# A change to a kernel

A Trainium2 kernel in raw Bass. Each change is traced through the code before it is run; then its result is given, and at the end why.

## The inputs

From the reference program:

~~~python
kernel_name = 'mk_xattn_seq_d2_seqx_r4_8c29da'
~~~

The reference program's inputs, by name, type and shape:

~~~text
x: float32 [2, 512, 320]
ctx_768: float32 [2, 1024, 192]
L0_xattn_w_q: float32 [320, 320]
L0_xattn_w_k: float32 [192, 320]
L0_xattn_w_v: float32 [192, 320]
L0_xattn_w_k_dis: float32 [192, 320]
L0_xattn_w_v_dis: float32 [192, 320]
L0_xattn_w_out: float32 [320, 320]
L0_xattn_b_out: float32 [320]
L1_xattn_Wq: float32 [320, 320]
L1_xattn_Wk: float32 [192, 320]
L1_xattn_Wv: float32 [192, 320]
L1_xattn_Wo: float32 [320, 320]
L1_xattn_bo: float32 [320]
~~~

## The kernel

This version passes the check below. Parts that the changes do not touch are left out, as marked.

~~~python
import concourse.bass as bass
import numpy as np
from concourse import mybir
from contextlib import ExitStack
ALU = mybir.AluOpType
ACT = mybir.ActivationFunctionType
AX = mybir.AxisListType
F32 = mybir.dt.float32
BF16 = mybir.dt.bfloat16
F32R = mybir.dt.float32r
def two_layer_cross_attention(nc, x, ctx_768, w_q0, w_k0, w_v0, w_kd0, w_vd0, w_out0, b_out0,
                              w_q1, w_k1, w_v1, w_o1, b_o1, out):
    B, SQ, DM = x.shape
    SK, DC = ctx_768.shape[1:]
    P = 128
    NT = B * SQ // P
    TB = NT // B
    NKT = SK // P
    H0, D0, NS, TOK = 8, 40, 3, 16
    SETS = (0, SK - TOK, TOK)
    KEY0 = NS * TOK
    COL0 = H0 * KEY0
    H1, D1, GH = 20, 16, 4
    GW = GH * D1
    GB = H1 // GH
    NG = B * GB
    CH = [(0, 128), (128, 128), (256, 64)]
    CC = [(0, 128), (128, 64)]
    HC = [(0, 3), (3, 3), (6, 2)]
    NPAIR = [(0, 0), (0, 1), (0, 2), (1, 0), (1, 1), (2, 0)]
    STK = len(NPAIR) * D1
    PB = 3
    BUF = 3
    LEAD = 12
    UNITS = GH * TB * 2
    MAX_BANK = [[0, 1, 0], [1, 0, 7, 1], [0, 7, 1, 0, 7], [1, 0, 7, 1], [0, 7, 1, 0], [1, 0, 1], [0, 1, 7, 0, 1], [7, 0, 1, 7]]
    PLACE = [sum(len(m) for m in MAX_BANK[:kt]) for kt in range(NKT)]
    KT_LEAD = PLACE.index(UNITS - LEAD)
    BANK_AT = sum(MAX_BANK, [])
    assert len(BANK_AT) == UNITS
    FREED_BY = []
    for at in range(UNITS):
        FREED_BY.append(next(d for d in range(1, UNITS + 1) if BANK_AT[at - d] == BANK_AT[at]))
    TAIL_BANK = (0, 1, 3, 4)
    k_parts = nc.dram_tensor("k_parts", [3, B * DM, SK], BF16, kind="Internal").ap()
    q_parts = nc.dram_tensor("q_parts", [3, B * DM, SQ], BF16, kind="Internal").ap()
    with ExitStack() as ctx:
        def sb(name, shape, dt=F32):
            return ctx.enter_context(nc.sbuf_tensor(name, shape, dt))
        def passing(*tensors):
            with ExitStack() as place:
                return [place.enter_context(nc.sbuf_tensor(name, shape, F32)) for name, shape in tensors]
        def sem(name):
            return ctx.enter_context(nc.semaphore(name))
        ident_f = sb("ident_f", [P, P])
        ident_b = sb("ident_b", [P, P], BF16)
        xs = sb("xs", [P, NT, DM])
        (cs,) = passing(("cs", [P, B * NKT, DC]))
        xTl, wq1l = passing(("xTl", [P, 2, B * SQ]), ("wq1l", [P, 3, DM]))
# ... lines 60 to 83 left out
        U = sb("U", [P, B, 3, DM])
        d0 = sb("d0", [P, 3, COL0])
        max0 = sb("max0", [P, 2, H0 * NS])
        sum0 = sb("sum0", [P, 2, H0 * NS])
        rec0 = sb("rec0", [P, 2, H0 * NS])
        (wo1,) = passing(("wo1", [P, 3, DM]))
        parts = sb("parts", [P, PB, 3, 512], BF16)
        rest = sb("rest", [P, 2, 512])
        x0Tl, wq0h, wq0l = passing(("x0Tl", [P, 2, B * SQ]), ("wq0h", [P, 3, DM]), ("wq0l", [P, 3, DM]))
        _, cTl = passing(("KS_first_buffers", [P, (BUF - 1) * GH * SK // 2]), ("cTl", [P, 1, B * SK]))
        KS = sb("KS", [P, BUF, GH, SK], BF16)
        QS = sb("QS", [P, BUF, GH, SQ], BF16)
        q0T = QS[:, :, :, :].rearrange("p a b c -> p (a b c)").bitcast(F32).rearrange(
            "p (c t) -> p c t", c=3)
        V = sb("V", [P, NG, NKT, GW])
        VS = sb("VS", [P, BUF, NKT, GH, 2 * D1])
        vs = VS[:, :, :, :, :].rearrange("p a k h d -> p (a k h d)")
# ... lines 101 to 107 left out
        pT = pr[:, nk + nv:nk + nv + 2 * COL0].rearrange("p (r n) -> p r n", r=2)
        o_rec = sb("o_rec", [P, TB * GH])
        mx = sb("mx", [P, BUF, UNITS])
        neg = sb("neg", [P, TB * GH])
        neg_r = sb("neg_r", [P, TB * GH])
        one = sb("one", [P, TB * GH])
        neg_p = sb("neg_p", [P, 3, GH, TB], BF16)
        mT = sb("mT", [3 * GH, SQ], BF16)
        ps = ctx.enter_context(nc.psum_tensor("ps", [P, 8, 512], F32))
        x_in = [sem(f"x_in{b}") for b in range(B)]
        c_in = [sem(f"c_in{b}") for b in range(B)]
        wq0_in, wkv0_in, wout0_in = sem("wq0_in"), sem("wkv0_in"), sem("wout0_in")
        wq1_in, wk1_in, wv1_in, wo1_in, bias_in = sem("wq1_in"), sem("wk1_in"), sem("wv1_in"), sem("wo1_in"), sem("bias_in")
        id_step, id_ready, mask_step, mask_ready = sem("id_step"), sem("id_ready"), sem("mask_step"), sem("mask_ready")
        zero_ready, ones_ready = sem("zero_ready"), sem("ones_ready")
# ... lines 123 to 132 left out
        x1T_mm, x1T_copied, x1b_done = sem("x1T_mm"), sem("x1T_copied"), sem("x1b_done")
        cT_low, x1T_low, w_high, w_low = sem("cT_low"), sem("x1T_low"), sem("w_high"), sem("w_low")
        proj_mm, v_copied = sem("proj_mm"), sem("v_copied")
        hi_done, rest_done, mid_done, lo_done = sem("hi_done"), sem("rest_done"), sem("mid_done"), sem("lo_done")
        stored = [sem(f"stored{k}") for k in range(B * 9)]
        stack_in = [sem(f"stack_in{j}") for j in range(BUF)]
        v_staged, max_mm, max_done = sem("v_staged"), sem("max_mm"), sem("max_done")
        neg_made, neg_step, neg_done, mT_mm, turned_read, m_in = sem("neg_made"), sem("neg_step"), sem("neg_done"), sem("mT_mm"), sem("turned_read"), sem("m_in")
        s_mm, exp_done, pv_mm = sem("s_mm"), sem("exp_done"), sem("pv_mm")
        o_copied, oT_mm, o_rec_done, o_norm = sem("o_copied"), sem("oT_mm"), sem("o_rec_done"), sem("o_norm")
        fT_mm, fT_copied, fT_low, fin_mm, fin_added, out_done = sem("fT_mm"), sem("fT_copied"), sem("fT_low"), sem("fin_mm"), sem("fin_added"), sem("out_done")
# ... lines 144 to 146 left out
        STEPS = NT + 4
        k0, k1, v0 = k_units[0], k_units[1], v_units[0]
        plan = [k0[0:1] + v0[0:1], k0[1:2] + v0[1:2], k0[2:3] + v0[2:3], k0[3:4], k0[4:5], k0[5:6],
                [], [], q_units[0], v0[3:4] + k1[0:1], v0[4:5], v0[5:6]]
# ... lines 151 to 158 left out
        AHEAD_BANK = [n % 2 for n in range(done)] + [TAIL_BANK[n % len(TAIL_BANK)] for n in range(len(ahead_units) - done)]
        BANK_BEFORE = [max([m for m in range(n) if AHEAD_BANK[m] == AHEAD_BANK[n]], default=None) for n in range(len(ahead_units))]
        tail = []
# ... lines 162 to 166 left out
        TURN = 2 + next(n for n, (_, units) in enumerate(tail) if (0, UNITS - 1) in units)
        assert TURN < len(tail)
        f_tail = sum(len(step) for step in plan)
        order = [u for step in plan for u in step] + late
        split_no = {u: k for k, u in enumerate(u for u in order if u[0] != "v")}
        PROJ = (5, 6, 7)
        block = ctx.enter_context(nc.Block())
        def group_index(g):
            return g if isinstance(g, int) else g.with_bounds(min_val=0, max_val=NG - 1)
        def xT_bank(u):
            return u if u < 3 else u + 1
        def q0_bank(w):
            return (w + 3 if w < 3 else w + 6) % 4
        split_weights = [(wq0, wq0h, wq0l, 2, wq0_in), (wk1, wk1h, wk1l, 1, wk1_in), (wv1, wv1h, wv1l, 1, wv1_in), (wq1, wq1h, wq1l, 2, wq1_in),
                         (wo1, wo1h, wo1l, 2, wo1_in)]
        def products(w_cols, wh, wl, x_cols, xh, xl):
            whole = wh.shape[1] - 1
            rows = CH[2][1]
            pairs = []
            for k in range(whole):
                pairs += [(wh[:, k, w_cols], xh[:, k, x_cols]), (wh[:, k, w_cols], xl[:, k, x_cols]), (wl[:, k, w_cols], xh[:, k, x_cols])]
            pairs += [(wh[:, whole, w_cols], xh[:, whole, x_cols]), (wl[0:rows, whole, w_cols], xh[0:rows, whole, x_cols])]
            return [(a.bitcast(F32R), b.bitcast(F32R)) for a, b in pairs]
        def outputs_over_sums(g, o):
            dst = attn[:, :, bass.ds(group_index(g), 1), :].rearrange("p q o (h d) -> p q (o h) d", d=D1)
            o = o.rearrange("p (m c) -> p m c", c=2 * D1)[:, :, 0:D1].rearrange("p (q h) d -> p q h d", q=TB)
            return dst, o, o_rec[:, :].rearrange("p (q h) -> p q h", q=TB).unsqueeze(3).to_broadcast([P, TB, GH, D1])
        def load_weight(eng, dst, w, rows, s):
            whole, rest = w.shape[0] // rows, w.shape[0] % rows
            eng.dma_start(dst[0:rows, 0:whole, :], w[0:whole * rows, :].rearrange("(c p) n -> p c n", p=rows)).then_inc(s, 16)
            eng.dma_start(dst[0:rest, whole, :], w[whole * rows:, :]).then_inc(s, 16)
        @block.sync
        def _(sp):
# ... lines 200 to 209 left out
            def store(u):
                k = split_no[u]
                sp.wait_ge(lo_done, k + 1)
                r = k % PB
                if u[0] == "q":
                    r0, n = CH[u[2]]
                    dst = q_parts[:, u[1] * DM + r0:u[1] * DM + r0 + n, :].rearrange("a r n -> r a n")
                    sp.dma_start(dst, parts[0:n, r, :, :]).then_inc(stored[k], 16)
                else:
                    r0, n = CH[u[2]]
                    dst = k_parts[:, u[1] * DM + r0:u[1] * DM + r0 + n, u[3] * 512:u[3] * 512 + 512].rearrange("a r n -> r a n")
                    sp.dma_start(dst, parts[0:n, r, :, :]).then_inc(stored[k], 16)
            def load(g, j, stack, scratch, parts_of):
                for n, a in enumerate(parts_of):
                    v = scratch[a, bass.ds(group_index(g) * GW, GW), :].rearrange("(h d) n -> d h n", d=D1)
                    sp.dma_start(stack[n * D1:n * D1 + D1, j, :, :], v).then_inc(stack_in[j], 16)
            def load_k(g, j):
                load(g, j, KS, k_parts, [pk for _, pk in NPAIR])
            def load_q(g, j):
                load(g, j, QS, q_parts, [pq for pq, _ in NPAIR])
            def scratch_written(units):
                for u in units:
                    sp.wait_ge(stored[split_no[u]], 16)
            for u in k_units[0]:
                store(u)
            scratch_written(k_units[0])
            load_k(0, 0)
            load_k(1, 1)
            store(q_units[0][0])
            store(q_units[0][1])
            scratch_written(q_units[0][0:1])
            sp.wait_ge(s0_mm, NT)
            load_q(0, 0)
            for u in q_units[0][2:]:
# ... lines 244 to 248 left out
            scratch_written(q_units[0][1:] + k_units[1] + q_units[1])
            def max_rows(g, j):
                sp.wait_ge(turned_read, 2 * g if not isinstance(g, int) or g else 1)
                sp.dma_start(QS[STK:STK + 3, j, :, :], mT[:, :]).then_inc(m_in, 16)
            max_rows(0, 0)
            with sp.Fori(0, NG // BUF) as i:
                for j in range(BUF):
                    g = i * BUF + j
                    if j < BUF - 1:
                        sp.wait_ge(s_mm, g * 16 + 1)
                        load_k(g + 2, (j + 2) % BUF)
                        load_q(g + 2, (j + 2) % BUF)
                    else:
                        with sp.If(i < NG // BUF - 1):
                            sp.wait_ge(s_mm, g * 16 + 1)
                            load_k(g + 2, (j + 2) % BUF)
                            load_q(g + 2, (j + 2) % BUF)
# ... lines 266 to 271 left out
        def _(pool):
            def diagonal(m, done):
                pool.affine_select(out=m, in_=m, compare_op=ALU.not_equal, fill=1.0, base=0,
                                   pattern=[[-1, P]], channel_multiplier=1).then_inc(done, 1)
            pool.memset(ident_f[:, :], 0.0).then_inc(id_step, 1)
            pool.memset(ident_b[:, :], 0.0).then_inc(id_step, 1)
            pool.memset(mask_k[:, :], 1.0).then_inc(mask_step, 1)
            pool.wait_ge(id_step, 2)
            diagonal(ident_f[:, :], id_ready)
            diagonal(ident_b[:, :], id_ready)
            mk = mask_k[:, :].rearrange("p (h k) -> p h k", h=3)
            mv = mask_v[:, :].rearrange("p (h k) -> p h k", h=3)
            pool.wait_ge(mask_step, 1)
# ... lines 285 to 289 left out
            pool.wait_ge(mask_step, 3)
            pool.tensor_scalar(mask_v[:, :], mask_k[:, :], 0.5, None, ALU.mult).then_inc(mask_step, 1)
            pool.wait_ge(mask_step, 4)
            pool.tensor_scalar(mv[:, :, TOK:2 * TOK], mk[:, :, TOK:2 * TOK], 1.0, None, ALU.mult).then_inc(mask_ready, 1)
            pool.memset(v0bd, 0.0).then_inc(zero_ready, 1)
            pair_of_ones = float(np.array([0x3F803F80], np.uint32).view(np.float32)[0])
            pool.memset(one[:, :], 1.0).then_inc(ones_ready, 1)
            for b in range(B):
                pool.wait_ge(x_in[b], 16)
                pool.wait_ge(xT_mm, 3 * b + 3)
# ... lines 300 to 302 left out
            pool.wait_ge(w_low, 2 * len(split_weights))
            pool.memset(VS[:, :, :, :, :], 1.0).then_inc(ones_ready, 1)
            pool.wait_ge(q0_mm, 3 * B)
            pool.wait_ge(mask_ready, 1)
            pool.wait_ge(zero_ready, 1)
            pool.wait_ge(xb_done, B)
            pool.wait_ge(ones_ready, 2)
            pool.memset(KS[STK:STK + 3, 0:BUF - 1, :, :].rearrange("p a b c -> p (a b c)").bitcast(F32), pair_of_ones).then_inc(ones_ready, 1)
            pool.wait_ge(ones_ready, 3)
            def split(u):
                if u[0] == "v":
                    return
                k = split_no[u]
                n = CH[u[2]][1]
                pool.wait_ge(mid_done, k + 1)
                pool.tensor_tensor(parts[0:n, k % PB, 2, :], rest[0:n, k % 2, :], parts[0:n, k % PB, 1, :],
                                   ALU.subtract).then_inc(lo_done, 1)
            for s in range(STEPS):
                if 1 <= s <= NT:
                    t = s - 1
                    pool.wait_ge(rec0_done, t + 1)
                    e = d0[:, t % 3, :].rearrange("p (g k) -> p g k", k=TOK)
                    rb = rec0[:, t % 2, :].unsqueeze(2).to_broadcast([P, H0 * NS, TOK])
                    pool.tensor_tensor(e, e, rb, ALU.mult).then_inc(norm0_done, 1)
                for u in plan[s - 1] if s else []:
                    split(u)
                if 4 <= s < NT + 4:
                    t = s - 4
                    pool.wait_ge(x1T_mm, t + 1)
                    pool.tensor_tensor(xs[:, t, :], xs[:, t, :], bias1[:, :], ALU.add).then_inc(x1b_done, 1)
            for u in plan[-1]:
                split(u)
            def stage_v(g, j):
                src = V[:, bass.ds(group_index(g), 1), :, :].rearrange("p o k (h d) -> p (o k) h d", h=GH)
                pool.tensor_copy(VS[:, j, :, :, 0:D1], src).then_inc(v_staged, 1)
            def neg_parts(g):
                pool.wait_ge(neg_made, g + 1)
                pool.wait_ge(mT_mm, g)
                pv = [neg_p[:, a, :, :].rearrange("p h q -> p (h q)") for a in range(3)]
                pool.tensor_tensor(pv[0], neg[:, :], one[:, :], ALU.mult).then_inc(neg_step, 1)
                pool.wait_ge(neg_step, g * 3 + 1)
                pool.tensor_tensor(neg_r[:, :], neg[:, :], pv[0], ALU.subtract).then_inc(neg_step, 1)
                pool.wait_ge(neg_step, g * 3 + 2)
                pool.tensor_tensor(pv[1], neg_r[:, :], one[:, :], ALU.mult).then_inc(neg_step, 1)
                pool.wait_ge(neg_step, g * 3 + 3)
                pool.tensor_tensor(pv[2], neg_r[:, :], pv[1], ALU.subtract).then_inc(neg_done, 1)
            def divide(g):
                pool.wait_ge(o_rec_done, g + 1)
                pool.tensor_tensor(*outputs_over_sums(g, o_turned[:, :]), ALU.mult).then_inc(o_norm, 1)
            pool.wait_ge(ones_ready, 3)
            for u, _ in tail:
                split(u)
            neg_parts(0)
            pool.wait_ge(v_copied, B * NKT)
            stage_v(0, 0)
            pool.wait_ge(v_staged, 1)
            pool.memset(KS[STK:STK + 3, BUF - 1, :, :].rearrange("p b c -> p (b c)").bitcast(F32), pair_of_ones).then_inc(ones_ready, 1)
            pool.wait_ge(ones_ready, 4)
            with pool.Fori(0, NG // BUF) as i:
                for j in range(BUF):
                    g = i * BUF + j
# ... lines 364 to 373 left out
        def _(act):
# ... lines 375 to 378 left out
            def copy_q0(b, c0, c1):
                for c in range(c0, c1):
                    w = 3 * b + c
                    n = HC[c][1] * D0
                    act.wait_ge(q0_mm, w + 1)
                    act.copy(q0T[0:n, c, b * SQ:(b + 1) * SQ], ps[0:n, q0_bank(w), :]).then_inc(q0_copied, 1)
            def copy_context(v):
                qd, c = v // 2, v % 2
                n = CC[c][1]
                act.wait_ge(cT_mm, v + 1)
                act.copy(cT[0:n, c, qd * 512:qd * 512 + 512].bitcast(F32R), ps[0:n, 4 + v % 4, :]).then_inc(cT_copied, 1)
            def weight_high(w, high, low, whole, w_in):
                n = CH[2][1]
                act.wait_ge(w_in, 32)
                act.copy(high[:, 0:whole, :].bitcast(F32R), w[:, 0:whole, :]).then_inc(w_high, 1)
                act.copy(high[0:n, whole, :].bitcast(F32R), w[0:n, whole, :]).then_inc(w_high, 1)
                act.copy(high[n:2 * n, whole, :].bitcast(F32R), w[0:n, whole, :]).then_inc(w_high, 1)
            def x_transposed(b):
                for c, (_, n) in enumerate(CH):
                    act.wait_ge(xT_mm, 3 * b + c + 1)
                    act.copy(x0T[0:n, c, b * SQ:(b + 1) * SQ].bitcast(F32R), ps[0:n, xT_bank(3 * b + c), :]).then_inc(x_high, 1)
# ... lines 400 to 415 left out
            for y in range(3 * B):
                b, k = y // 3, y % 3
                act.wait_ge(u_mm, y + 1)
                act.copy(U[:, b, k, :], ps[:, 6 + y % 2, 0:DM]).then_inc(u_copied, 1)
            behind = []
            def second_part():
                while behind:
                    k, n = behind.pop(0)
                    act.wait_ge(rest_done, k + 1)
                    act.copy(parts[0:n, k % PB, 1, :], rest[0:n, k % 2, :]).then_inc(mid_done, 1)
            def take(u, f):
                if len(behind) == 2 or f >= f_tail:
                    second_part()
                act.wait_ge(proj_mm, f + 1)
                if u[0] == "v":
                    g0 = u[1] * GB
                    act.copy(V[:, g0:g0 + GB, u[2], :], ps[:, PROJ[f % 3], 0:DM].rearrange("p (g n) -> p g n", g=GB)).then_inc(v_copied, 1)
                    return
                k = split_no[u]
                n = CH[u[2]][1]
                if k >= PB:
                    act.wait_ge(stored[k - PB], 16)
                act.copy(parts[0:n, k % PB, 0, :], ps[0:n, PROJ[f % 3], :]).then_inc(hi_done, 1)
                behind.append((k, n))
            def mT_copy(g, bank=7):
                act.wait_ge(mT_mm, g + 1)
                if not isinstance(g, int):
                    act.wait_ge(m_in, g * 16)
                act.copy(mT[:, :], ps[:, bank, :].bitcast(BF16)[0:3 * GH, 0:SQ]).then_inc(turned_read, 1)
            f = 0
            for s in range(STEPS):
                if s < NT:
                    act.wait_ge(sub0_done, s + 1)
                    act.activation(d0[:, s % 3, :], d0[:, s % 3, :], ACT.Exp, scale=float(D0) ** -0.5).then_inc(exp0_done, 1)
                second_part()
                if 2 <= s < NT + 2:
                    t = s - 2
                    act.wait_ge(pT_mm, t + 1)
# ... lines 454 to 469 left out
            def exp_pair(g, kt, p):
                n = g * 16 + (2 * kt + p)
                act.wait_ge(s_mm, n + 1)
                if kt >= 2:
                    act.wait_ge(pv_mm, g * NKT + (kt - 1))
                act.activation(probs[:, (2 * kt + p) % 4, :, :], ps[:, 2 + 2 * p:4 + 2 * p, :], ACT.Exp,
                               scale=float(D1) ** -0.5).then_inc(exp_done, 1)
            def copy_o(g):
                act.wait_ge(pv_mm, g * NKT + NKT)
                act.copy(o_raw[:, :], ps[:, 6, :]).then_inc(o_copied, 1)
            def copy_turned(g):
                act.wait_ge(oT_mm, g + 1)
                act.copy(o_turned[:, :], ps[:, 7, :]).then_inc(turned_read, 1)
            def copy_final(t):
                act.wait_ge(fT_mm, t + 1)
                if t >= 2:
                    act.wait_ge(fin_mm, t - 1)
                bk = 0 if t < TB else 2 + t % 2
                act.copy(oT[:, t % 2, 0:2, :].bitcast(F32R), ps[:, bk, 0:2 * P].rearrange("p (c n) -> p c n", c=2)).then_inc(fT_copied, 1)
                act.copy(oT[0:64, t % 2, 2, :].bitcast(F32R), ps[0:64, bk, 2 * P:3 * P]).then_inc(fT_copied, 1)
# ... lines 490 to 527 left out
        def _(dve):
            def x_transposed(b):
                for c, (_, n) in enumerate(CH):
                    cols = slice(b * SQ, (b + 1) * SQ)
                    low = x0Tl[:, c, cols] if c < 2 else x0T[n:2 * n, 2, cols]
                    dve.wait_ge(x_high, 3 * b + c + 1)
                    dve.tensor_tensor(low.bitcast(F32R), ps[0:n, xT_bank(3 * b + c), :], x0T[0:n, c, cols], ALU.subtract).then_inc(x_low, 1)
            def weight_low(m):
                w, high, low, whole, _ = split_weights[m]
                n = CH[2][1]
                dve.wait_ge(w_high, 3 * m + 3)
                dve.tensor_tensor(low[:, 0:whole, :].bitcast(F32R), w[:, 0:whole, :], high[:, 0:whole, :], ALU.subtract).then_inc(w_low, 1)
                dve.tensor_tensor(low[0:n, whole, :].bitcast(F32R), w[0:n, whole, :], high[0:n, whole, :], ALU.subtract).then_inc(w_low, 1)
# ... lines 541 to 569 left out
            def leave_rest(u, f):
                if u[0] == "v":
                    return
                k = split_no[u]
                n = CH[u[2]][1]
                dve.wait_ge(hi_done, k + 1)
                if k >= 2:
                    dve.wait_ge(lo_done, k - 1)
                dve.tensor_tensor(rest[0:n, k % 2, :], ps[0:n, PROJ[f % 3], :], parts[0:n, k % PB, 0, :],
                                  ALU.subtract).then_inc(rest_done, 1)
            def maximum(g, j, u, bank):
                n = g * UNITS + u
                dve.wait_ge(max_mm, n + 1)
                dve.tensor_reduce(mx[:, j, u:u + 1], ps[:, bank, :], AX.X, ALU.max).then_inc(max_done, 1)
            def negate(g, j):
                dve.wait_ge(max_done, g * UNITS + UNITS)
                dve.wait_ge(neg_done, g)
                dve.tensor_reduce(neg[:, :], mx[:, j, :].rearrange("p (m h) -> p m h", h=2), AX.X, ALU.max,
                                  negate=True).then_inc(neg_made, 1)
            f = 0
            for s in range(STEPS):
# ... lines 591 to 630 left out
            def invert_sums(g, o, read):
                dve.wait_ge(*read)
                dve.reciprocal(o_rec[:, :], o.rearrange("p (m c) -> p m c", c=2 * D1)[:, :, D1]).then_inc(o_rec_done, 1)
# ... lines 634 to 644 left out
                    def maxima():
                        for n, bank in enumerate(MAX_BANK[kt]):
                            maximum(g + ahead - j, ahead % BUF, (PLACE[kt] + n + LEAD) % UNITS, bank)
# ... lines 648 to 664 left out
            def final_low(t):
                bank = ps[:, 0 if t < TB else 2 + t % 2, :]
                dve.wait_ge(fT_copied, 2 * t + 2)
                dve.tensor_tensor(oTl[:, t % 2, :, :].bitcast(F32R), bank[:, 0:2 * P].rearrange("p (c n) -> p c n", c=2),
                                  oT[:, t % 2, 0:2, :], ALU.subtract).then_inc(fT_low, 1)
                dve.tensor_tensor(oT[64:P, t % 2, 2, :].bitcast(F32R), bank[0:64, 2 * P:3 * P], oT[0:64, t % 2, 2, :],
                                  ALU.subtract).then_inc(fT_low, 1)
            def final(t):
                dve.wait_ge(fin_mm, t + 1)
                dve.wait_ge(x1b_done, t + 1)
                bk = 1 if t < TB else 4 + t % 2
                dve.tensor_tensor(xs[:, t, :], ps[:, bk, 0:DM], xs[:, t, :], ALU.add).then_inc(fin_added, 1)
# ... lines 677 to 691 left out
        def _(pe):
            def mm_chain(dst, pairs, s=None):
                for n, (l, r) in enumerate(pairs):
                    m = pe.matmul(dst, l, r, start=(n == 0), stop=(n == len(pairs) - 1))
                if s is not None:
                    m.then_inc(s, 1)
                return m
            pe.wait_ge(id_ready, 1)
            def turn_x(b):
                pe.wait_ge(x_in[b], 16)
                for c, (r0, n) in enumerate(CH):
                    u = 3 * b + c
                    for k in range(TB):
                        m = pe.transpose(ps[0:n, xT_bank(u), k * P:(k + 1) * P], xs[:, b * TB + k, r0:r0 + n], ident_f[:, :])
                    m.then_inc(xT_mm, 1)
            def queries0(b, c0, c1):
                pe.wait_ge(w_low, 2)
                pe.wait_ge(x_low, 3 * b + 3)
                if b:
                    pe.wait_ge(q0_copied, 3)
                for c in range(c0, c1):
                    h0, nh = HC[c]
                    mm_chain(ps[0:nh * D0, q0_bank(3 * b + c), :],
                             products(slice(h0 * D0, (h0 + nh) * D0), wq0h, wq0l, slice(b * SQ, (b + 1) * SQ), x0T, x0Tl), q0_mm)
# ... lines 716 to 719 left out
            def turn_context(v):
                qd, c = v // 2, v % 2
                r0, n = CC[c]
                pe.wait_ge(c_in[qd // 2], 16)
                if v >= 4:
                    pe.wait_ge(cT_low, v - 3)
                for k in range(4):
                    m = pe.transpose(ps[0:n, 4 + v % 4, k * P:(k + 1) * P], cs[:, qd * 4 + k, r0:r0 + n], ident_f[:, :])
                m.then_inc(cT_mm, 1)
# ... lines 729 to 754 left out
            def evacuated(u):
                if u[0] == "v":
                    pe.wait_ge(v_copied, u[1] * NKT + u[2] + 1)
                else:
                    pe.wait_ge(rest_done, split_no[u] + 1)
            def project(u, f):
                bank = PROJ[f % 3]
                pe.wait_ge(w_low, 2 * len(split_weights))
                pe.wait_ge(cT_low, 8)
                if f >= 3:
                    evacuated(order[f - 3])
                if u[0] == "k":
                    _, b, c, h = u
                    r0, n = CH[c]
                    keys = slice(b * SK + h * 512, b * SK + h * 512 + 512)
                    mm_chain(ps[0:n, bank, :], products(slice(r0, r0 + n), wk1h, wk1l, keys, cT, cTl), proj_mm)
                elif u[0] == "v":
                    _, b, t = u
                    pairs = products(slice(0, DM), wv1h, wv1l, slice(b * SK + t * P, b * SK + (t + 1) * P), cT, cTl)
                    mm_chain(ps[:, bank, 0:DM], [(x_part, w_part) for w_part, x_part in pairs], proj_mm)
                else:
                    _, b, c = u
                    r0, n = CH[c]
                    pe.wait_ge(x1T_low, 2 * TB * (b + 1))
                    mm_chain(ps[0:n, bank, :], products(slice(r0, r0 + n), wq1h, wq1l, slice(b * SQ, (b + 1) * SQ), xT, xTl), proj_mm)
            def max_scores(j, u, bank):
                h, qt, half = u // (2 * TB), u // 2 % TB, u % 2
                pe.matmul(ps[:, bank, :], QS[0:STK, j, h, qt * P:(qt + 1) * P], KS[0:STK, j, h, half * 512:half * 512 + 512],
                          start=True, stop=True).then_inc(max_mm, 1)
            per_load = 16 * 2 * len(NPAIR)
            def max_ahead(units):
                for g, m in units:
                    k = g * UNITS + m
                    if k == 0:
                        pe.wait_ge(sub0_done, NT)
                    if m == 0:
                        pe.wait_ge(stack_in[g], per_load)
                    if k == AHEAD_BANK.index(3):
                        pe.wait_ge(x1_added, NT)
                    if k == AHEAD_BANK.index(4):
                        pe.wait_ge(x1T_low, 2 * NT)
                    if BANK_BEFORE[k] is not None:
                        pe.wait_ge(max_done, BANK_BEFORE[k] + 1)
                    max_scores(g, m, AHEAD_BANK[k])
# ... lines 799 to 836 left out
            def neg_rows(g, bank=7):
                pe.wait_ge(neg_done, g + 1)
                for qt in range(TB):
                    m = pe.transpose(ps[:, bank, :].bitcast(BF16)[0:3 * GH, qt * P:(qt + 1) * P], neg_p[:, :, :, qt], ident_b[:, :])
                m.then_inc(mT_mm, 1)
            def scores(g, j, kt, p):
                n = g * 16 + (2 * kt + p)
                if not isinstance(n, int) or n >= 2:
                    pe.wait_ge(exp_done, n - 1)
                for h in (2 * p, 2 * p + 1):
                    m = pe.matmul(ps[:, 2 + h, :], KS[0:STK + 3, j, h, kt * P:(kt + 1) * P], QS[0:STK + 3, j, h, :],
                                  start=True, stop=True)
                m.then_inc(s_mm, 1)
            def values(g, j, kt):
                pe.wait_ge(exp_done, g * 16 + (2 * kt + 2))
                for h in range(GH):
                    m = pe.matmul(ps[2 * D1 * h:2 * D1 * (h + 1), 6, :], VS[:, j, kt, h, :],
                                  probs[:, (2 * kt + h // 2) % 4, h % 2, :], start=(kt == 0), stop=(kt == NKT - 1))
                m.then_inc(pv_mm, 1)
            def turn_o(g):
                pe.wait_ge(o_copied, g)
                if isinstance(g, int) and g == NG:
                    pe.wait_ge(turned_read, 2 * g - 1)
                elif isinstance(g, int):
                    pe.wait_ge(turned_read, 2 * g)
                else:
                    pe.wait_ge(turned_read, 2 * g)
                    pe.wait_ge(max_done, g * UNITS + UNITS + LEAD)
                for qt in range(TB):
                    m = pe.transpose(ps[:, 7, qt * P:(qt + 1) * P], o_raw[:, qt * P:(qt + 1) * P], ident_f[:, :])
                m.then_inc(oT_mm, 1)
            def final_turn(t):
                b, qt = t // TB, t % TB
                if t < TB:
                    pe.wait_ge(o_norm, GB)
                    if t == 0:
                        pe.wait_ge(max_done, NG * UNITS)
                    else:
                        pe.wait_ge(fT_low, 2 * t)
                else:
                    pe.wait_ge(o_norm, NG)
                    pe.wait_ge(fT_low, 2 * (t - 1))
                bk = 0 if t < TB else 2 + t % 2
                for c in range(2):
                    pe.transpose(ps[:, bk, c * P:(c + 1) * P], attn[:, qt, b * GB + 2 * c:b * GB + 2 * c + 2, :].rearrange("p g n -> p (g n)"), ident_f[:, :])
                pe.transpose(ps[0:64, bk, 2 * P:3 * P], attn[:, qt, b * GB + 4, :], ident_f[:, :]).then_inc(fT_mm, 1)
            def final_mm(t):
                pe.wait_ge(fT_low, 2 * t + 2)
                if t < TB:
                    if t >= 1:
                        pe.wait_ge(fin_added, t)
                else:
                    pe.wait_ge(fin_added, t - 1)
                bk = 1 if t < TB else 4 + t % 2
                mm_chain(ps[:, bk, 0:DM], [(x_part, w_part) for w_part, x_part in
                                                products(slice(0, DM), wo1h, wo1l, slice(0, P), oT[:, t % 2, :, :], oTl[:, t % 2, :, :])], fin_mm)
            def group(g, j, i, last):
                for kt in range(NKT):
# ... lines 895 to 909 left out
                    def maxima_if(n0, n1):
                        if last or n0 == n1 or kt < KT_LEAD or j < BUF - 1:
                            maxima(n0, n1)
                        else:
                            with pe.If(i < NG // BUF - 1):
                                maxima(n0, n1)
                    maxima_if(0, 2)
                    if kt < NKT - 1:
                        scores(g, j, kt + 1, 0)
                    elif not last:
                        pe.wait_ge(m_in, g * 16 + 32)
                        if j == 1:
                            pe.wait_ge(ones_ready, 4)
                        scores(g + 1, (j + 1) % BUF, 0, 0)
                    count = len(MAX_BANK[kt])
                    late_from = min(3, count - 1)
# ... lines 926 to 943 left out
                            final_turn(kt // 2)
                        else:
                            final_mm(kt // 2)
            pe.wait_ge(id_ready, 2)
            for n, (u, units) in enumerate(tail):
                project(u, f)
                f += 1
                max_ahead(units)
                if n == TURN:
                    neg_rows(0, 2)
            for u in order[-3:]:
                evacuated(u)
            pe.wait_ge(ones_ready, 3)
            pe.wait_ge(max_done, len(ahead_units))
            pe.wait_ge(m_in, 16)
            scores(0, 0, 0, 0)
            scores(0, 0, 0, 1)
            with pe.Fori(0, NG // BUF) as i:
# ... lines 962 to 970 left out
_INS = ['x', 'ctx_768', 'L0_xattn_w_q', 'L0_xattn_w_k', 'L0_xattn_w_v', 'L0_xattn_w_k_dis', 'L0_xattn_w_v_dis',
        'L0_xattn_w_out', 'L0_xattn_b_out', 'L1_xattn_Wq', 'L1_xattn_Wk', 'L1_xattn_Wv', 'L1_xattn_Wo', 'L1_xattn_bo']
_OUTS = [((2, 512, 320), 'float32')]
def kernel(**inputs):
# ... lines 975 to 980 left out
    for name in _INS:
        a = _np.ascontiguousarray(inputs[name])
        arrays[f"in_{name}_dram"] = a
        args.append(nc.dram_tensor(f"in_{name}_dram", a.shape, _mybir.dt.from_np(a.dtype), kind="ExternalInput").ap())
    for i, (shape, dtype) in enumerate(_OUTS):
        dt = _mybir.dt.from_np(_np.dtype(dtype))
        args.append(nc.dram_tensor(f"out_{i}_dram", shape, dt, kind="ExternalOutput").ap())
# ... lines 988 to 992 left out
~~~

## The check

Each version is built for the chip and then run in the instruction-level simulator with its race detector on. The run must end, and the outputs must be finite and agree with the reference within bounds. A version can fail by a data race, a semaphore race, a deadlock, NaN or inf, wrong values, a read of memory that it has not written, or a refusal by the build. The simulator fills memory that was never written with NaN and refuses most reads of bytes that still belong to an earlier tile.

## Change 1, to the kernel above

~~~diff
--- before.py
+++ after.py
@@ -27,8 +27,11 @@
     CH = [(0, 128), (128, 128), (256, 64)]
     CC = [(0, 128), (128, 64)]
     HC = [(0, 3), (3, 3), (6, 2)]
-    NPAIR = [(0, 0), (0, 1), (0, 2), (1, 0), (1, 1), (2, 0)]
+    NPAIR = [(0, 0), (0, 1), (1, 0)]
     STK = len(NPAIR) * D1
+    HALF = P // 2
+    PAIRS = GH // 2
+    SIDES = [(0, slice(0, STK)), (HALF, slice(HALF, HALF + STK))]
     PB = 3
     BUF = 3
     LEAD = 12
@@ -42,8 +45,8 @@
     for at in range(UNITS):
         FREED_BY.append(next(d for d in range(1, UNITS + 1) if BANK_AT[at - d] == BANK_AT[at]))
     TAIL_BANK = (0, 1, 3, 4)
-    k_parts = nc.dram_tensor("k_parts", [3, B * DM, SK], BF16, kind="Internal").ap()
-    q_parts = nc.dram_tensor("q_parts", [3, B * DM, SQ], BF16, kind="Internal").ap()
+    k_parts = nc.dram_tensor("k_parts", [2, B * DM, SK], F32, kind="Internal").ap()
+    q_parts = nc.dram_tensor("q_parts", [2, B * DM, SQ], F32, kind="Internal").ap()
     with ExitStack() as ctx:
         def sb(name, shape, dt=F32):
             return ctx.enter_context(nc.sbuf_tensor(name, shape, dt))
@@ -53,7 +56,6 @@
         def sem(name):
             return ctx.enter_context(nc.semaphore(name))
         ident_f = sb("ident_f", [P, P])
-        ident_b = sb("ident_b", [P, P], BF16)
         xs = sb("xs", [P, NT, DM])
         (cs,) = passing(("cs", [P, B * NKT, DC]))
         xTl, wq1l = passing(("xTl", [P, 2, B * SQ]), ("wq1l", [P, 3, DM]))
@@ -87,14 +89,12 @@
         sum0 = sb("sum0", [P, 2, H0 * NS])
         rec0 = sb("rec0", [P, 2, H0 * NS])
         (wo1,) = passing(("wo1", [P, 3, DM]))
-        parts = sb("parts", [P, PB, 3, 512], BF16)
-        rest = sb("rest", [P, 2, 512])
+        parts = sb("parts", [P, PB, 2, 512])
         x0Tl, wq0h, wq0l = passing(("x0Tl", [P, 2, B * SQ]), ("wq0h", [P, 3, DM]), ("wq0l", [P, 3, DM]))
-        _, cTl = passing(("KS_first_buffers", [P, (BUF - 1) * GH * SK // 2]), ("cTl", [P, 1, B * SK]))
-        KS = sb("KS", [P, BUF, GH, SK], BF16)
-        QS = sb("QS", [P, BUF, GH, SQ], BF16)
-        q0T = QS[:, :, :, :].rearrange("p a b c -> p (a b c)").bitcast(F32).rearrange(
-            "p (c t) -> p c t", c=3)
+        _, cTl = passing(("KS_first_buffers", [P, (BUF - 1) * PAIRS * SK]), ("cTl", [P, 1, B * SK]))
+        KS = sb("KS", [P, BUF, PAIRS, SK], F32R)
+        QS = sb("QS", [P, BUF, PAIRS, SQ], F32R)
+        (q0T,) = passing(("q0T", [P, 3, B * SQ]))
         V = sb("V", [P, NG, NKT, GW])
         VS = sb("VS", [P, BUF, NKT, GH, 2 * D1])
         vs = VS[:, :, :, :, :].rearrange("p a k h d -> p (a k h d)")
@@ -108,11 +108,9 @@
         pT = pr[:, nk + nv:nk + nv + 2 * COL0].rearrange("p (r n) -> p r n", r=2)
         o_rec = sb("o_rec", [P, TB * GH])
         mx = sb("mx", [P, BUF, UNITS])
-        neg = sb("neg", [P, TB * GH])
-        neg_r = sb("neg_r", [P, TB * GH])
-        one = sb("one", [P, TB * GH])
-        neg_p = sb("neg_p", [P, 3, GH, TB], BF16)
-        mT = sb("mT", [3 * GH, SQ], BF16)
+        neg = sb("neg", [P, PAIRS, TB, 2])
+        neg_p = sb("neg_p", [P, 2, 2, PAIRS, TB])
+        mT = sb("mT", [2 * GH, SQ])
         ps = ctx.enter_context(nc.psum_tensor("ps", [P, 8, 512], F32))
         x_in = [sem(f"x_in{b}") for b in range(B)]
         c_in = [sem(f"c_in{b}") for b in range(B)]
@@ -133,11 +131,11 @@
         x1T_mm, x1T_copied, x1b_done = sem("x1T_mm"), sem("x1T_copied"), sem("x1b_done")
         cT_low, x1T_low, w_high, w_low = sem("cT_low"), sem("x1T_low"), sem("w_high"), sem("w_low")
         proj_mm, v_copied = sem("proj_mm"), sem("v_copied")
-        hi_done, rest_done, mid_done, lo_done = sem("hi_done"), sem("rest_done"), sem("mid_done"), sem("lo_done")
+        hi_done, lo_done = sem("hi_done"), sem("lo_done")
         stored = [sem(f"stored{k}") for k in range(B * 9)]
         stack_in = [sem(f"stack_in{j}") for j in range(BUF)]
         v_staged, max_mm, max_done = sem("v_staged"), sem("max_mm"), sem("max_done")
-        neg_made, neg_step, neg_done, mT_mm, turned_read, m_in = sem("neg_made"), sem("neg_step"), sem("neg_done"), sem("mT_mm"), sem("turned_read"), sem("m_in")
+        neg_made, neg_done, mT_mm, turned_read, m_in = sem("neg_made"), sem("neg_done"), sem("mT_mm"), sem("turned_read"), sem("m_in")
         s_mm, exp_done, pv_mm = sem("s_mm"), sem("exp_done"), sem("pv_mm")
         o_copied, oT_mm, o_rec_done, o_norm = sem("o_copied"), sem("oT_mm"), sem("o_rec_done"), sem("o_norm")
         fT_mm, fT_copied, fT_low, fin_mm, fin_added, out_done = sem("fT_mm"), sem("fT_copied"), sem("fT_low"), sem("fin_mm"), sem("fin_added"), sem("out_done")
@@ -221,8 +219,9 @@
                     sp.dma_start(dst, parts[0:n, r, :, :]).then_inc(stored[k], 16)
             def load(g, j, stack, scratch, parts_of):
                 for n, a in enumerate(parts_of):
-                    v = scratch[a, bass.ds(group_index(g) * GW, GW), :].rearrange("(h d) n -> d h n", d=D1)
-                    sp.dma_start(stack[n * D1:n * D1 + D1, j, :, :], v).then_inc(stack_in[j], 16)
+                    for side, (r0, _) in enumerate(SIDES):
+                        v = scratch[a, bass.ds(group_index(g) * GW, GW), :].rearrange("(p s d) n -> s d p n", s=2, d=D1)[side]
+                        sp.dma_start(stack[r0 + n * D1:r0 + n * D1 + D1, j, :, :].bitcast(F32), v).then_inc(stack_in[j], 16)
             def load_k(g, j):
                 load(g, j, KS, k_parts, [pk for _, pk in NPAIR])
             def load_q(g, j):
@@ -233,6 +232,7 @@
             for u in k_units[0]:
                 store(u)
             scratch_written(k_units[0])
+            sp.wait_ge(ones_ready, 4)
             load_k(0, 0)
             load_k(1, 1)
             store(q_units[0][0])
@@ -249,13 +249,16 @@
             scratch_written(q_units[0][1:] + k_units[1] + q_units[1])
             def max_rows(g, j):
                 sp.wait_ge(turned_read, 2 * g if not isinstance(g, int) or g else 1)
-                sp.dma_start(QS[STK:STK + 3, j, :, :], mT[:, :]).then_inc(m_in, 16)
+                for side, (r0, _) in enumerate(SIDES):
+                    sp.dma_start(QS[r0 + STK:r0 + STK + 2, j, :, :].bitcast(F32), mT[side * GH:(side + 1) * GH, :]).then_inc(m_in, 16)
             max_rows(0, 0)
             with sp.Fori(0, NG // BUF) as i:
                 for j in range(BUF):
                     g = i * BUF + j
                     if j < BUF - 1:
                         sp.wait_ge(s_mm, g * 16 + 1)
+                        if j == 0:
+                            sp.wait_ge(ones_ready, 6)
                         load_k(g + 2, (j + 2) % BUF)
                         load_q(g + 2, (j + 2) % BUF)
                     else:
@@ -274,11 +277,9 @@
                 pool.affine_select(out=m, in_=m, compare_op=ALU.not_equal, fill=1.0, base=0,
                                    pattern=[[-1, P]], channel_multiplier=1).then_inc(done, 1)
             pool.memset(ident_f[:, :], 0.0).then_inc(id_step, 1)
-            pool.memset(ident_b[:, :], 0.0).then_inc(id_step, 1)
             pool.memset(mask_k[:, :], 1.0).then_inc(mask_step, 1)
-            pool.wait_ge(id_step, 2)
+            pool.wait_ge(id_step, 1)
             diagonal(ident_f[:, :], id_ready)
-            diagonal(ident_b[:, :], id_ready)
             mk = mask_k[:, :].rearrange("p (h k) -> p h k", h=3)
             mv = mask_v[:, :].rearrange("p (h k) -> p h k", h=3)
             pool.wait_ge(mask_step, 1)
@@ -292,8 +293,6 @@
             pool.wait_ge(mask_step, 4)
             pool.tensor_scalar(mv[:, :, TOK:2 * TOK], mk[:, :, TOK:2 * TOK], 1.0, None, ALU.mult).then_inc(mask_ready, 1)
             pool.memset(v0bd, 0.0).then_inc(zero_ready, 1)
-            pair_of_ones = float(np.array([0x3F803F80], np.uint32).view(np.float32)[0])
-            pool.memset(one[:, :], 1.0).then_inc(ones_ready, 1)
             for b in range(B):
                 pool.wait_ge(x_in[b], 16)
                 pool.wait_ge(xT_mm, 3 * b + 3)
@@ -306,17 +305,13 @@
             pool.wait_ge(mask_ready, 1)
             pool.wait_ge(zero_ready, 1)
             pool.wait_ge(xb_done, B)
-            pool.wait_ge(ones_ready, 2)
-            pool.memset(KS[STK:STK + 3, 0:BUF - 1, :, :].rearrange("p a b c -> p (a b c)").bitcast(F32), pair_of_ones).then_inc(ones_ready, 1)
+            pool.wait_ge(ones_ready, 1)
+            def rows_of_ones(j0, j1):
+                for r0, _ in SIDES:
+                    rows = KS[r0 + HALF // 2:r0 + HALF, j0:j1, :, :].bitcast(F32)
+                    pool.memset(rows.rearrange("p a b c -> p (a b c)"), 1.0).then_inc(ones_ready, 1)
+            rows_of_ones(0, BUF - 1)
             pool.wait_ge(ones_ready, 3)
-            def split(u):
-                if u[0] == "v":
-                    return
-                k = split_no[u]
-                n = CH[u[2]][1]
-                pool.wait_ge(mid_done, k + 1)
-                pool.tensor_tensor(parts[0:n, k % PB, 2, :], rest[0:n, k % 2, :], parts[0:n, k % PB, 1, :],
-                                   ALU.subtract).then_inc(lo_done, 1)
             for s in range(STEPS):
                 if 1 <= s <= NT:
                     t = s - 1
@@ -324,40 +319,26 @@
                     e = d0[:, t % 3, :].rearrange("p (g k) -> p g k", k=TOK)
                     rb = rec0[:, t % 2, :].unsqueeze(2).to_broadcast([P, H0 * NS, TOK])
                     pool.tensor_tensor(e, e, rb, ALU.mult).then_inc(norm0_done, 1)
-                for u in plan[s - 1] if s else []:
-                    split(u)
                 if 4 <= s < NT + 4:
                     t = s - 4
                     pool.wait_ge(x1T_mm, t + 1)
                     pool.tensor_tensor(xs[:, t, :], xs[:, t, :], bias1[:, :], ALU.add).then_inc(x1b_done, 1)
-            for u in plan[-1]:
-                split(u)
             def stage_v(g, j):
                 src = V[:, bass.ds(group_index(g), 1), :, :].rearrange("p o k (h d) -> p (o k) h d", h=GH)
                 pool.tensor_copy(VS[:, j, :, :, 0:D1], src).then_inc(v_staged, 1)
             def neg_parts(g):
-                pool.wait_ge(neg_made, g + 1)
-                pool.wait_ge(mT_mm, g)
-                pv = [neg_p[:, a, :, :].rearrange("p h q -> p (h q)") for a in range(3)]
-                pool.tensor_tensor(pv[0], neg[:, :], one[:, :], ALU.mult).then_inc(neg_step, 1)
-                pool.wait_ge(neg_step, g * 3 + 1)
-                pool.tensor_tensor(neg_r[:, :], neg[:, :], pv[0], ALU.subtract).then_inc(neg_step, 1)
-                pool.wait_ge(neg_step, g * 3 + 2)
-                pool.tensor_tensor(pv[1], neg_r[:, :], one[:, :], ALU.mult).then_inc(neg_step, 1)
-                pool.wait_ge(neg_step, g * 3 + 3)
-                pool.tensor_tensor(pv[2], neg_r[:, :], pv[1], ALU.subtract).then_inc(neg_done, 1)
+                pool.wait_ge(neg_made, 2 * g + 2)
+                high, low = (neg_p[:, :, a, :, :].rearrange("x s p q -> x p q s") for a in range(2))
+                pool.tensor_tensor(low, neg[:, :, :, :], high, ALU.subtract).then_inc(neg_done, 1)
             def divide(g):
                 pool.wait_ge(o_rec_done, g + 1)
                 pool.tensor_tensor(*outputs_over_sums(g, o_turned[:, :]), ALU.mult).then_inc(o_norm, 1)
-            pool.wait_ge(ones_ready, 3)
-            for u, _ in tail:
-                split(u)
             neg_parts(0)
             pool.wait_ge(v_copied, B * NKT)
             stage_v(0, 0)
             pool.wait_ge(v_staged, 1)
-            pool.memset(KS[STK:STK + 3, BUF - 1, :, :].rearrange("p b c -> p (b c)").bitcast(F32), pair_of_ones).then_inc(ones_ready, 1)
-            pool.wait_ge(ones_ready, 4)
+            rows_of_ones(BUF - 1, BUF)
+            pool.wait_ge(ones_ready, 5)
             with pool.Fori(0, NG // BUF) as i:
                 for j in range(BUF):
                     g = i * BUF + j
@@ -417,15 +398,7 @@
                 b, k = y // 3, y % 3
                 act.wait_ge(u_mm, y + 1)
                 act.copy(U[:, b, k, :], ps[:, 6 + y % 2, 0:DM]).then_inc(u_copied, 1)
-            behind = []
-            def second_part():
-                while behind:
-                    k, n = behind.pop(0)
-                    act.wait_ge(rest_done, k + 1)
-                    act.copy(parts[0:n, k % PB, 1, :], rest[0:n, k % 2, :]).then_inc(mid_done, 1)
             def take(u, f):
-                if len(behind) == 2 or f >= f_tail:
-                    second_part()
                 act.wait_ge(proj_mm, f + 1)
                 if u[0] == "v":
                     g0 = u[1] * GB
@@ -435,19 +408,17 @@
                 n = CH[u[2]][1]
                 if k >= PB:
                     act.wait_ge(stored[k - PB], 16)
-                act.copy(parts[0:n, k % PB, 0, :], ps[0:n, PROJ[f % 3], :]).then_inc(hi_done, 1)
-                behind.append((k, n))
+                act.copy(parts[0:n, k % PB, 0, :].bitcast(F32R), ps[0:n, PROJ[f % 3], :]).then_inc(hi_done, 1)
             def mT_copy(g, bank=7):
                 act.wait_ge(mT_mm, g + 1)
                 if not isinstance(g, int):
-                    act.wait_ge(m_in, g * 16)
-                act.copy(mT[:, :], ps[:, bank, :].bitcast(BF16)[0:3 * GH, 0:SQ]).then_inc(turned_read, 1)
+                    act.wait_ge(m_in, g * 32)
+                act.copy(mT[:, :], ps[0:2 * GH, bank, :]).then_inc(turned_read, 1)
             f = 0
             for s in range(STEPS):
                 if s < NT:
                     act.wait_ge(sub0_done, s + 1)
                     act.activation(d0[:, s % 3, :], d0[:, s % 3, :], ACT.Exp, scale=float(D0) ** -0.5).then_inc(exp0_done, 1)
-                second_part()
                 if 2 <= s < NT + 2:
                     t = s - 2
                     act.wait_ge(pT_mm, t + 1)
@@ -573,10 +544,8 @@
                 k = split_no[u]
                 n = CH[u[2]][1]
                 dve.wait_ge(hi_done, k + 1)
-                if k >= 2:
-                    dve.wait_ge(lo_done, k - 1)
-                dve.tensor_tensor(rest[0:n, k % 2, :], ps[0:n, PROJ[f % 3], :], parts[0:n, k % PB, 0, :],
-                                  ALU.subtract).then_inc(rest_done, 1)
+                dve.tensor_tensor(parts[0:n, k % PB, 1, :].bitcast(F32R), ps[0:n, PROJ[f % 3], :], parts[0:n, k % PB, 0, :],
+                                  ALU.subtract).then_inc(lo_done, 1)
             def maximum(g, j, u, bank):
                 n = g * UNITS + u
                 dve.wait_ge(max_mm, n + 1)
@@ -584,7 +553,10 @@
             def negate(g, j):
                 dve.wait_ge(max_done, g * UNITS + UNITS)
                 dve.wait_ge(neg_done, g)
-                dve.tensor_reduce(neg[:, :], mx[:, j, :].rearrange("p (m h) -> p m h", h=2), AX.X, ALU.max,
+                halves = mx[:, j, :].rearrange("x (p q h s) -> x p q s h", p=PAIRS, q=TB, h=2)
+                dve.tensor_reduce(neg[:, :, :, :], halves, AX.X, ALU.max, negate=True).then_inc(neg_made, 1)
+                dve.wait_ge(mT_mm, g)
+                dve.tensor_reduce(neg_p[:, :, 0, :, :].bitcast(F32R).rearrange("x s p q -> x p q s"), halves, AX.X, ALU.max,
                                   negate=True).then_inc(neg_made, 1)
             f = 0
             for s in range(STEPS):
@@ -756,7 +728,7 @@
                 if u[0] == "v":
                     pe.wait_ge(v_copied, u[1] * NKT + u[2] + 1)
                 else:
-                    pe.wait_ge(rest_done, split_no[u] + 1)
+                    pe.wait_ge(lo_done, split_no[u] + 1)
             def project(u, f):
                 bank = PROJ[f % 3]
                 pe.wait_ge(w_low, 2 * len(split_weights))
@@ -778,10 +750,11 @@
                     pe.wait_ge(x1T_low, 2 * TB * (b + 1))
                     mm_chain(ps[0:n, bank, :], products(slice(r0, r0 + n), wq1h, wq1l, slice(b * SQ, (b + 1) * SQ), xT, xTl), proj_mm)
             def max_scores(j, u, bank):
-                h, qt, half = u // (2 * TB), u // 2 % TB, u % 2
-                pe.matmul(ps[:, bank, :], QS[0:STK, j, h, qt * P:(qt + 1) * P], KS[0:STK, j, h, half * 512:half * 512 + 512],
+                pair, qt, half, side = u // (4 * TB), u // 4 % TB, u // 2 % 2, u % 2
+                rows = SIDES[side][1]
+                pe.matmul(ps[:, bank, :], QS[rows, j, pair, qt * P:(qt + 1) * P], KS[rows, j, pair, half * 512:half * 512 + 512],
                           start=True, stop=True).then_inc(max_mm, 1)
-            per_load = 16 * 2 * len(NPAIR)
+            per_load = 16 * 2 * 2 * len(NPAIR)
             def max_ahead(units):
                 for g, m in units:
                     k = g * UNITS + m
@@ -837,14 +810,15 @@
             def neg_rows(g, bank=7):
                 pe.wait_ge(neg_done, g + 1)
                 for qt in range(TB):
-                    m = pe.transpose(ps[:, bank, :].bitcast(BF16)[0:3 * GH, qt * P:(qt + 1) * P], neg_p[:, :, :, qt], ident_b[:, :])
+                    m = pe.transpose(ps[0:2 * GH, bank, qt * P:(qt + 1) * P], neg_p[:, :, :, :, qt].rearrange("x s a p -> x (s a p)"), ident_f[:, :])
                 m.then_inc(mT_mm, 1)
             def scores(g, j, kt, p):
                 n = g * 16 + (2 * kt + p)
                 if not isinstance(n, int) or n >= 2:
                     pe.wait_ge(exp_done, n - 1)
-                for h in (2 * p, 2 * p + 1):
-                    m = pe.matmul(ps[:, 2 + h, :], KS[0:STK + 3, j, h, kt * P:(kt + 1) * P], QS[0:STK + 3, j, h, :],
+                for side, (r0, _) in enumerate(SIDES):
+                    rows = slice(r0, r0 + STK + 2)
+                    m = pe.matmul(ps[:, 2 + 2 * p + side, :], KS[rows, j, p, kt * P:(kt + 1) * P], QS[rows, j, p, :],
                                   start=True, stop=True)
                 m.then_inc(s_mm, 1)
             def values(g, j, kt):
@@ -917,9 +891,7 @@
                     if kt < NKT - 1:
                         scores(g, j, kt + 1, 0)
                     elif not last:
-                        pe.wait_ge(m_in, g * 16 + 32)
-                        if j == 1:
-                            pe.wait_ge(ones_ready, 4)
+                        pe.wait_ge(m_in, g * 32 + 64)
                         scores(g + 1, (j + 1) % BUF, 0, 0)
                     count = len(MAX_BANK[kt])
                     late_from = min(3, count - 1)
@@ -944,7 +916,6 @@
                             final_turn(kt // 2)
                         else:
                             final_mm(kt // 2)
-            pe.wait_ge(id_ready, 2)
             for n, (u, units) in enumerate(tail):
                 project(u, f)
                 f += 1
@@ -953,9 +924,8 @@
                     neg_rows(0, 2)
             for u in order[-3:]:
                 evacuated(u)
-            pe.wait_ge(ones_ready, 3)
             pe.wait_ge(max_done, len(ahead_units))
-            pe.wait_ge(m_in, 16)
+            pe.wait_ge(m_in, 32)
             scores(0, 0, 0, 0)
             scores(0, 0, 0, 1)
             with pe.Fori(0, NG // BUF) as i:
~~~

### Trace

1. The diff, hunk by hunk.
- Constants: `NPAIR` has 3 pairs, so STK = 48. New are HALF = 64, PAIRS = 2 and SIDES at partitions 0 and 64.
- `k_parts`, `q_parts`: two F32 parts instead of three BF16.
- SBUF: `ident_b`, `rest`, `neg_r`, `one` go; `parts` is `[P, 3, 2, 512]` F32; `KS`, `QS` are F32R over PAIRS; `q0T` moves from a view of `QS` to a `passing` region just before `V`; `neg`, `neg_p`, `mT` are reshaped.
- Semaphores: `rest_done`, `mid_done`, `neg_step` go.
- sync: `load` issues one DMA per side; new waits are `ones_ready` 4 before `load_k(0, 0)` and `ones_ready` 6 in the loop; `max_rows` issues two DMAs.
- gpsimd: `id_step` wait is 1; the memset of `one` goes; `rows_of_ones` makes two memsets per call; `split` goes; `neg_parts` is one subtract.
- scalar: `second_part` goes; `mT_copy` waits in units of 32.
- vector: the low part goes straight to `parts`; `negate` makes two reductions.
- tensor: `evacuated` waits on `lo_done`; `max_scores`, `neg_rows`, `scores` are reindexed; the `ones_ready` waits go; `m_in` waits double.

2. Sizes. B = 2, SQ = 512, SK = 1024, so TB = 4, NT = 8, UNITS = 32, NG = 10. `KS` was 3·4·1024·2 = 24576 bytes per partition and is 3·2·1024·4 = 24576. `QS` stays 12288. `parts` goes from 9216 to 12288, while `rest` frees 4096. No growth there needs a total.

3. Does `per_load` match the DMAs? `load` makes 3·2 = 6 DMAs, and K and Q together make 12, or 192. The constant is 16·2·2·3 = 192. Both agree.

4. Rows of a side. Data fills 0..47, and the rows that `max_rows` writes are 48 and 49 in `QS`. `scores` reads `slice(r0, r0 + STK + 2)`, 50 rows from 0 or 64. `KS` rows 48 and 49 come from `rows_of_ones`, which covers r0+32..r0+63. Its rows 32..47 overlap the third loaded part, so the memset must precede the load. This is why sync has acquired a wait on `ones_ready`.

5. Is that wait's number reachable at that place? Increments of `ones_ready` in the new code, all on gpsimd:
- `pool.memset(VS[:, :, :, :, :], 1.0).then_inc(ones_ready, 1)` gives 1.
- `rows_of_ones(0, BUF - 1)` gives 2 and 3.
- `rows_of_ones(BUF - 1, BUF)` gives 4 and 5.
The removed `pool.memset(one[:, :], 1.0).then_inc(ones_ready, 1)` was the first of the old four. The gpsimd waits have been renumbered to fit: `wait_ge(ones_ready, 1)`, then 3, then 5. Sync asks for 4 before `load_k(0, 0)`, so it needs one memset of the second call.

6. Could a left-out line supply an increment? The old chain was `one` 1, `VS` 2, first `KS` 3, last `KS` 4. Old gpsimd waited 2 after `VS`, and old tensor waited 3 for the first `KS` rows and 4 for the last. An additional hidden increment would let those waits pass before their memsets. The printed waits therefore account for exactly four before and five now.

7. What must happen before the second `rows_of_ones`? In gpsimd's order: the layer-0 loop, then `neg_parts(0)`, `stage_v(0, 0)`, and only then `rows_of_ones(BUF - 1, BUF)`. `neg_parts(0)` begins with `pool.wait_ge(neg_made, 2 * g + 2)`, which is 2. The increments of `neg_made` come from `negate`, after `dve.wait_ge(max_done, g * UNITS + UNITS)`, 32 for group 0. `max_done` 32 needs 32 `max_scores` of group 0. Before unit 0, `max_ahead` does `pe.wait_ge(stack_in[g], per_load)`, 192 on `stack_in[0]`. That semaphore is raised only by `load_k` and `load_q` into slot 0, and `load_k(0, 0)` stands behind sync's wait for 4.

8. Running it by hand: sync stores the six units of `k_units[0]`, passes `scratch_written`, and stops with `ones_ready` = 3. Tensor stops at `stack_in[0]` = 0, at the latest when `max_ahead` asks for unit 0. Vector lacks `max_mm`, so `neg_made` stays 0. Gpsimd stops in `neg_parts(0)`. The cycle sync → gpsimd → vector → tensor → sync has no other way out. A shorter stop may come first: scalar's `take` for k = 9 waits on `stored[6]`, a q unit whose store also lies behind sync's wait. Either way no schedule escapes.

9. The second new wait, `sp.wait_ge(ones_ready, 6)` at j = 0, exceeds the final total of 5, so it could not be met either, even had the first one passed.

10. `q0T` over `V`. `passing` releases its region before `V` is allocated, as with `KS_first_buffers` and `KS`, so the 12288 bytes of `q0T` would lie on the first part of `V` (20480 bytes). `plan[0]` already holds `v0[0:1]`, whose copy writes `V[:, 0:5, 0, :]` (taking its key tile as 0): floats 0..63 and 512..575, and so on. Floats 512..575 are queries of batch 1's first tile in `q0T`, read by a later layer-0 score. Does anything hold the copy back until those reads? No printed line does. For the early v units tensor's `evacuated` orders the later reads after the copy, which points to clobbered values; a later unit might be a race. The layer-0 score lines are left out, so this remains a likely second fault, not one placed in time.

11. `m_in`: two DMAs per group give 32. `mT_copy(g)` waits g·32, the loop waits g·32 + 64 and the start waits 32. The counts agree.

12. `neg_made` makes two increments per group, and `neg_parts` waits 2g + 2, which includes the high part it reads. `negate` waits `mT_mm` g before rewriting the high half, and gpsimd's low write follows through `neg_made`. The removed gpsimd wait is thus covered.

13. `parts`: the low subtract reads one PSUM input and one SBUF input starting at partition 0, which is legal. `store` waits `lo_done` k+1, and `evacuated` waits the same, after vector's PSUM read. Slot reuse is held by `stored[k - PB]` before the high copy. This part stands.

14. Weighing. The count error in steps 5 to 8 rests on printed lines and stops every schedule before layer 1 begins; step 9 repeats it. The overlay of step 10 could show as a race beforehand, but its timing depends on left-out lines, and values are never compared if the run does not end. The forecast is a hang: sync waits for `ones_ready` 4 while gpsimd can give only 3 until sync has loaded.

Verdict before the run: it deadlocks (chance of passing: 2 in 100).

### Result

The version read memory that it had not written, or went out of bounds.

~~~text
RuntimeError: Attempt to read data for sbuf tensor q0T (id: 52) accessed memory that's potentially conflicting with
  - V (line 52, 
~~~

## Trying a fix

Step 10 holds: the refused read of `q0T` meets bytes of `V`. Placing the 12288-byte region before `QS` restores the old overlay, guarded by `s0_mm`. Steps 5 to 9 need counts 3 and 5; a `lo_done` wait is added as a precaution over `cTl`.

~~~diff
--- before.py
+++ after.py
@@ -94,6 +94,6 @@
         _, cTl = passing(("KS_first_buffers", [P, (BUF - 1) * PAIRS * SK]), ("cTl", [P, 1, B * SK]))
         KS = sb("KS", [P, BUF, PAIRS, SK], F32R)
+        (q0T,) = passing(("q0T", [P, 3, B * SQ]))
         QS = sb("QS", [P, BUF, PAIRS, SQ], F32R)
-        (q0T,) = passing(("q0T", [P, 3, B * SQ]))
         V = sb("V", [P, NG, NKT, GW])
         VS = sb("VS", [P, BUF, NKT, GH, 2 * D1])
@@ -233,5 +233,5 @@
                 store(u)
             scratch_written(k_units[0])
-            sp.wait_ge(ones_ready, 4)
+            sp.wait_ge(ones_ready, 3)
             load_k(0, 0)
             load_k(1, 1)
@@ -259,5 +259,5 @@
                         sp.wait_ge(s_mm, g * 16 + 1)
                         if j == 0:
-                            sp.wait_ge(ones_ready, 6)
+                            sp.wait_ge(ones_ready, 5)
                         load_k(g + 2, (j + 2) % BUF)
                         load_q(g + 2, (j + 2) % BUF)
@@ -338,4 +338,5 @@
             stage_v(0, 0)
             pool.wait_ge(v_staged, 1)
+            pool.wait_ge(lo_done, len(split_no))
             rows_of_ones(BUF - 1, BUF)
             pool.wait_ge(ones_ready, 5)
~~~

`q0T` and `QS` both take 12288 bytes, and `load_q(0, 0)` waits for `s0_mm` NT, so no later tensor writes the queries before their reads. Counts 3 and 5 are reached by the first and second `rows_of_ones` without help from sync. The new `lo_done` wait needs only projections and stores, with `neg_parts(0)` already behind it. Left-out loop lines and the new precision could still hide a fault, but the printed counts agree. Chance of passing: 82 in 100.

The patched version passed the check.

The run confirms the repair and, with it, that the numbers 3 and 5 are reachable; the patched version was not run on a chip. The need of the added `lo_done` wait is a guess at left-out lines. "Without help from sync" fails for 5: `neg_parts(0)` needs sync's loads. "Only projections and stores" fails too: `sp.wait_ge(s0_mm, NT)` precedes later stores.

## Why change 1 failed

The rule comes from the message: in the simulator, SBUF bytes may in most reads be read through a tensor only while they still belong to it. A buffer released at allocation lies on whatever is allocated next, so that successor's first write to the shared bytes must wait for the buffer's last read. Before the change the queries were a view of `QS`, and sync's wait on the layer-0 scores kept every load into `QS` behind them.

A chip would likely be harmed too: by the printed order, the copy into `V` puts value projections where queries are still to be read, though the score lines are left out.

The trace in hindsight. Step 10 found the overlay, but called it "a likely second fault, not one placed in time". Step 14 ranked the hang first because "values are never compared if the run does not end". That left out a third way for the overlay to show. The check's text says that the simulator refuses some reads by whom the bytes belong to, and the message shows such a refusal, so the run stops at the read itself.

The order was in the printed code. `plan[0]` holds `v0[0:1]`, so `V` is written early in layer 0. The hang of step 8 needs `max_scores` of group 0, and `max_ahead` holds its unit 0 behind `pe.wait_ge(sub0_done, NT)`; its shorter stop needs ten split units, past the first steps of `plan`.

The counts of steps 5 to 9 hold: `ones_ready` reaches 3 before `neg_parts(0)` and ends at 5. The patched version lowers 4 to 3 and 6 to 5 and runs to its end. The hang was never reached in a run, because the refused read came first.

To carry over. When a change moves a buffer released at allocation onto another successor, find the successor's first write to the shared bytes and check that a wait puts it after the old buffer's last read. When a deadlock is also found, ask which of the two the simulator meets first, since it stops at the refused read.
